# A change to a kernel

A Trainium2 kernel in raw Bass. Each change is traced through the code before it is run; then its result is given, and at the end why.

## The inputs

From the reference program:

~~~python
kernel_name = 'mk_vit_tower_d1_tok_img768_r4_ecd18a'
~~~

The reference program's inputs, by name, type and shape:

~~~text
x: float32 [2, 32, 128, 128]
L0_tok_conv_w: float32 [128, 32, 8, 8]
L0_tok_conv_b: float32 [128]
L0_tok_ln1_g: float32 [2, 128]
L0_tok_ln1_b: float32 [2, 128]
L0_tok_qkv_w: float32 [2, 128, 1536]
L0_tok_out_w: float32 [2, 512, 128]
L0_tok_out_b: float32 [2, 128]
L0_tok_ln2_g: float32 [2, 128]
L0_tok_ln2_b: float32 [2, 128]
L0_tok_ff1_w: float32 [2, 128, 512]
L0_tok_ff1_b: float32 [2, 512]
L0_tok_ff2_w: float32 [2, 512, 128]
L0_tok_ff2_b: float32 [2, 128]
L0_tok_lnf_g: float32 [128]
L0_tok_lnf_b: float32 [128]
L0_tok_head_w: float32 [128, 192]
L0_tok_head_b: float32 [192]
L0_attn_W_qkv: float32 [192, 576]
L0_attn_W_out: float32 [192, 192]
L0_attn_b_out: float32 [192]
L0_ffn_w_fc: float32 [768, 192]
L0_ffn_b_fc: float32 [768]
L0_ffn_w_proj: float32 [192, 768]
L0_ffn_b_proj: float32 [192]
L0_ffn_alpha_e: float32 [3]
L0_ffn_alpha_r: float32 [3]
~~~

## The kernel

This version passes the check below. Parts that the changes do not touch are left out, as marked.

~~~python
from contextlib import ExitStack
import numpy as np
import concourse.bass as bass
from concourse import mybir
F32 = mybir.dt.float32
F32R = mybir.dt.float32r
ALU = mybir.AluOpType
ACT = mybir.ActivationFunctionType
AX_X = mybir.AxisListType.X
P = 128
IMAGES, LAYERS = 2, 2
CHANNELS, SIDE, PATCH = 32, 128, 8
TOKENS = (SIDE // PATCH) ** 2
TILES = TOKENS // P
D = 128
KCONV = CHANNELS * PATCH * PATCH // P
HEADS, DH = 8, 64
INNER = HEADS * DH
PAIRS = INNER // P
FF = 512
FC = FF // P
E = 192
EC = 96
ECH = E // EC
H3, D3 = 12, 16
HMAX = 768
HC = HMAX // P
# ... lines 28 to 30 left out
HSEG, ESEG = HMAX // SEG, E // SEG
EPS_LN, EPS_Z = 1e-5, 1e-6
STEPS = IMAGES * LAYERS
COL = {}
# ... lines 35 to 44 left out
def build(nc, small, embed0, patches1, qkv_w, rest_w, rows, mix, fc_w, proj_w, head_w, aqkv_w, aout_w, out):
    with ExitStack() as ctx:
        def sb(name, shape, dt=F32):
            return ctx.enter_context(nc.sbuf_tensor(name, shape, dt))
        def sem(name):
            return ctx.enter_context(nc.semaphore(name))
        def sems(name):
            return [sem(f"{name}{i}") for i in range(IMAGES)]
# ... lines 53 to 57 left out
        ident = small_sb[:, 0:P]
        headmask = small_sb[0:EC, P:P + EC]
        def col(name, n=0, parts=P):
            at = P + EC + COL[name][0] + n
            return small_sb[0:parts, at:at + 1]
# ... lines 63 to 71 left out
        qkvw_parts = [parts(f"qkvw{l}", [P, 3 * INNER]) for l in range(LAYERS)]
        ff1w_parts = [parts(f"ff1w{l}", [P, FF]) for l in range(LAYERS)]
        aqkvw_parts = parts("aqkvw", [EC, ECH, 3 * E])
# ... lines 75 to 99 left out
        def ff2w(l, c):
            at = PAIRS * D + FF + c * D
# ... lines 102 to 106 left out
        hb = per_image("hb", [P, TILES, E])
# ... lines 108 to 111 left out
        xn = per_image("xn", [P, TILES, E])
        yT = per_image("yT", [P, TOKENS])
        yT_hi, yT_lo = (list(z) for z in zip(*(parts(f"yT{i}", [P, TOKENS]) for i in range(IMAGES))))
        yT3_hi, yT3_lo = (list(z) for z in zip(*(parts(f"yT3_{i}", [EC, ECH, TOKENS]) for i in range(IMAGES))))
        nkmax = per_image("nkmax", [P, PAIRS])
        kexp = shared("kexp", [P, PAIRS, TOKENS])
        ksum = per_image("ksum", [P, PAIRS])
        rksum = per_image("rksum", [P, PAIRS])
        ktok = shared("ktok", [P, TILES, INNER])
        vtok = shared("vtok", [P, TILES, INNER])
        nqmax = per_image("nqmax", [P, TILES, HEADS])
        q = shared("q", [P, TILES, INNER])
        qsum = per_image("qsum", [P, TILES, HEADS])
        rqsum = per_image("rqsum", [P, TILES, HEADS])
        qn = shared("qn", [P, TILES, INNER])
        qT = shared("qT", [P, TILES, INNER])
        ctxbd = shared("ctxbd", [P, PAIRS, P])
        cw = shared("cw", [P, PAIRS, D])
        hid = shared("hid", [P, FC, TOKENS])
# ... lines 131 to 136 left out
        hid3 = [patches1_sb[:, HC * i:HC * (i + 1), :] for i in range(IMAGES)]
        kv3 = per_image("kv3", [EC, ECH, EC])
# ... lines 139 to 141 left out
        qzT3 = per_image("qzT3", [EC, ECH, TOKENS])
        cw3 = per_image("cw3", [EC, ECH, E])
        outs = per_image("outs", [P, TILES, E])
# ... lines 145 to 150 stand in the diff
            + [f"qkv{l}" for l in range(LAYERS)] + [f"rest{l}" for l in range(LAYERS)])}
        consts_set = sem("consts_set")
        zeroed = sem("zeroed")
        alpha_ready = sem("alpha_ready")
        mix_psum = sem("mix_psum")
        mix_copied = sem("mix_copied")
        split_hi, split_lo = ({n: sem(f"{n}_{part}") for n in ("qkv0", "qkv1", "ff1_0", "ff1_1", "aqkv", "fc")}
                              for part in ("hi", "lo"))
        fc_mixed = sem("fc_mixed")
        mixed_weights = sem("mixed_weights")
        conv_done, embT_ready, emb_turned, x_ready = (sems(n) for n in ("conv_done", "embT_ready", "emb_turned", "x_ready"))
        stats_done, mv_done, var_ready, rstd_ready, xn_ready, turned, yT_ready, yT_hi_ready, yT_lo_ready = (
            sems(n) for n in ("stats_done", "mv_done", "var_ready", "rstd_ready", "xn_ready", "turned", "yT_ready",
                              "yT_hi_ready", "yT_lo_ready"))
# ... lines 165 to 170 stand in the diff
        q_turned, qT_ready, ctx_done, ctxbd_ready, cw_done, rksum_ready, cw_ready, att_done = (
            sems(n) for n in ("q_turned", "qT_ready", "ctx_done", "ctxbd_ready", "cw_done", "rksum_ready",
                              "cw_ready", "att_done"))
        x_mid, ff1_done, hid_ready, ff2_done, x_new = (
            sems(n) for n in ("x_mid", "ff1_done", "hid_ready", "ff2_done", "x_new"))
        h_ready, hb_ready, h2_ready, outs_ready, stored = (
            sems(n) for n in ("h_ready", "hb_ready", "h2_ready", "outs_ready", "stored"))
        head_done, qk3_done, v3_done, qk3m_ready, qk3e_ready, qk3_ready, v3_ready = (
            sem(n) for n in ("head_done", "qk3_done", "v3_done", "qk3m_ready", "qk3e_ready", "qk3_ready", "v3_ready"))
        kv3_done, kv3_ready, ksum3_ready, qks3_ready, den3_sum, den3_ready, z3_ready, qz3_ready = (
            sem(n) for n in ("kv3_done", "kv3_ready", "ksum3_ready", "qks3_ready", "den3_sum", "den3_ready",
                             "z3_ready", "qz3_ready"))
        cw3_done, cw3_ready, qz3_turned, qzT3_ready, out3_done, fc_done, hid3_ready, proj_done = (
            sem(n) for n in ("cw3_done", "cw3_ready", "qz3_turned", "qzT3_ready", "out3_done", "fc_done",
                             "hid3_ready", "proj_done"))
        def LN1(l):
            return 2 * l
        def LN2(l):
            return 2 * l + 1
        LNF, LN3, LN4 = 2 * LAYERS, 2 * LAYERS + 1, 2 * LAYERS + 2
        block = ctx.enter_context(nc.Block())
        @block.sync
        def _(sp):
            sp.dma_start(small_sb[:], small).then_inc(loaded["small"], 16)
            per = KCONV // CONV_PIECES
            half = KCONV // 2
            for j in range(CONV_PIECES):
                sp.dma_start(embed_sb[:, j * per:(j + 1) * per, :],
                             embed0[:, j * per:(j + 1) * per, :]).then_inc(loaded[f"embed{j}"], 16)
                if j == 0:
                    sp.dma_start(mix_sb[:], mix).then_inc(loaded["mix"], 16)
            sp.dma_start(patches1_sb[:, 0:half, :], patches1[:, 0:half, :]).then_inc(loaded["patches1a"], 16)
            sp.dma_start(qkvw[0][:], qkv_w[0]).then_inc(loaded["qkv0"], 16)
            sp.dma_start(patches1_sb[:, half:, :], patches1[:, half:, :]).then_inc(loaded["patches1b"], 16)
            sp.dma_start(restw[0][:], rest_w[0]).then_inc(loaded["rest0"], 16)
            sp.dma_start(rows_sb[:], rows.to_broadcast([P, NROW])).then_inc(loaded["rows"], 16)
            sp.dma_start(projw_raw[:], proj_w).then_inc(loaded["proj"], 16)
            sp.dma_start(restw[1][:], rest_w[1]).then_inc(loaded["rest1"], 16)
            sp.dma_start(headw[:], head_w).then_inc(loaded["head"], 16)
            sp.dma_start(aoutw[:], aout_w).then_inc(loaded["aout"], 16)
            sp.wait_ge(conv_done[0], 1)
            sp.wait_ge(conv_done[1], 1)
            sp.dma_start(qkvw[1], qkv_w[1]).then_inc(loaded["qkv1"], 16)
# ... lines 214 to 235 stand in the diff
                        pe.wait_ge(loaded[f"embed{c // (KCONV // CONV_PIECES)}"], 16)
                    if i == 1 and c % (KCONV // 2) == 0:
                        pe.wait_ge(loaded["patches1a" if c == 0 else "patches1b"], 16)
                    rhs = embed_sb[:, c, D:] if i == 0 else patches1_sb[:, c, :]
                    mm = nc.tensor.matmul(dst[:, 0:TOKENS], embed_sb[:, c, 0:D], rhs,
# ... lines 241 to 243 left out
            def embedding_to_tokens(i, dst):
                pe.wait_ge(embT_ready[i], 1)
                for t in range(TILES):
                    mm = nc.tensor.transpose(dst[:, t * D:(t + 1) * D], embT[i][:, t * P:(t + 1) * P], ident)
                mm.then_inc(emb_turned[i], 1)
            def turn_norm(i, n, dst):
                pe.wait_ge(xn_ready[i], n + 1)
                for t in range(TILES):
                    if n <= LNF:
                        mm = nc.tensor.transpose(dst[:, t * P:(t + 1) * P], xn[i][:, t, 0:D], ident)
                    else:
                        for c in range(ECH):
                            at = c * TOKENS + t * P
                            mm = nc.tensor.transpose(dst[0:EC, at:at + P], xn[i][:, t, c * EC:(c + 1) * EC], ident)
                mm.then_inc(turned[i], 1)
# ... lines 259 to 284 stand in the diff
                    for c in range(PAIRS):
                        mm = nc.tensor.transpose(KB[t][:, c * P:(c + 1) * P], kexp[i][:, c, t * P:(t + 1) * P], ident)
                    mm.then_inc(k_turned[i], 1)
# ... lines 288 to 303 left out
            def turn_q(l, i):
                for t in range(TILES):
                    pe.wait_ge(qn_ready[i], TILES * l + t + 1)
                    for c in range(PAIRS):
                        mm = nc.tensor.transpose(QB[t][:, c * P:(c + 1) * P], qn[i][:, t, c * P:(c + 1) * P], ident)
# ... lines 309 to 315 left out
                                          cw[i][:, c, :], start=(c == 0), stop=(c == PAIRS - 1))
                if t == TILES - 1:
                    mm.then_inc(att_done[i], 1)
# ... lines 319 to 330 stand in the diff
                pe.wait_ge(hid_ready[i], FC * (l + 1))
                for t in range(TILES):
                    for c in range(FC):
                        mm = nc.tensor.matmul(SB_[:, t * D:(t + 1) * D], hid[i][:, c, t * P:(t + 1) * P],
                                              ff2w(l, c), start=(c == 0), stop=(c == FC - 1))
                mm.then_inc(ff2_done[i], 1)
            def mix_masks():
                pe.wait_ge(loaded["mix"], 16)
                pe.wait_ge(alpha_ready, 3)
                for c in range(ECH):
                    nc.tensor.matmul(SB_[0:EC, c * HSEG:(c + 1) * HSEG], alpha_mask_e[:, c * EC:(c + 1) * EC],
                                     mask_hseg, start=True, stop=True)
                for c in range(HC):
                    at = 64 + c * (ESEG + 1)
                    nc.tensor.matmul(SB_[:, at:at + ESEG + 1], mask_h[:, c * P:(c + 1) * P], alpha_eseg[:],
                                     start=True, stop=True)
                nc.tensor.matmul(SB_[:, 128:128 + E], alpha[:], mask_e, start=True, stop=True).then_inc(mix_psum, 1)
            def head(i):
                pe.wait_ge(loaded["head"], 16)
                pe.wait_ge(yT_ready[i], LNF + 1)
                if i:
                    pe.wait_ge(kv3_ready, 1)
                for t in range(TILES):
                    mm = nc.tensor.matmul(KB[0][:, t * E:(t + 1) * E], yT[i][:, t * P:(t + 1) * P], headw[:],
                                          start=True, stop=True)
                mm.then_inc(head_done, 1)
# ... lines 357 to 367 stand in the diff
                    pe.wait_ge(h2_ready[0], 1)
# ... lines 369 to 375 stand in the diff
                    mm = nc.tensor.matmul(KB[1][:, 0:E], ones[:], qk3[i][:, t, E:2 * E],
                                          start=(t == 0), stop=(t == TILES - 1))
                mm.then_inc(kv3_done, 1)
                pe.wait_ge(v3_ready, TILES * i + TILES)
                for c in range(ECH):
                    for t in range(TILES):
                        mm = nc.tensor.matmul(KB[0][0:EC, c * EC:(c + 1) * EC], v3[i][:, t, c * EC:(c + 1) * EC],
                                              qk3[i][:, t, E + c * EC:E + (c + 1) * EC],
                                              start=(t == 0), stop=(t == TILES - 1))
                mm.then_inc(kv3_done, 1)
            def context_out3(i):
                pe.wait_ge(loaded["aout"], 16)
                pe.wait_ge(kv3_ready, i + 1)
                for c in range(ECH):
                    mm = nc.tensor.matmul(VB[0][0:EC, c * E:(c + 1) * E], kv3[i][:, c, :], aoutw[:, c, :],
                                          start=True, stop=True)
                mm.then_inc(cw3_done, 1)
            def turn_q3(i):
                pe.wait_ge(qz3_ready, i + 1)
                for t in range(TILES):
                    for c in range(ECH):
                        at = c * TOKENS + t * P
                        mm = nc.tensor.transpose(QB[0][0:EC, at:at + P], qz3[i][:, t, c * EC:(c + 1) * EC], ident)
                mm.then_inc(qz3_turned, 1)
            def attend3(i):
                pe.wait_ge(cw3_ready, i + 1)
                pe.wait_ge(qzT3_ready, i + 1)
                for t in range(TILES):
                    for c in range(ECH):
                        mm = nc.tensor.matmul(VB[1][:, t * E:(t + 1) * E], qzT3[i][:, c, t * P:(t + 1) * P],
                                              cw3[i][:, c, :], start=(c == 0), stop=(c == ECH - 1))
                mm.then_inc(out3_done, 1)
            def fc3(i, g):
# ... lines 409 to 432 stand in the diff
            conv(0, KB[0])
            mix_masks()
            embedding_to_tokens(0, KB[1])
            conv(1, QB[0], 0, half)
            turn_norm(0, LN1(0), CB)
            for s in range(STEPS):
                l, i = divmod(s, IMAGES)
                lp, ip = divmod(s - 1, IMAGES)
                if s == 0:
                    conv(1, QB[0], half, KCONV)
# ... lines 443 to 445 left out
                qkv_q(l, i)
                if s:
                    turn_norm(ip, LN2(lp), SB_)
# ... lines 449 to 457 stand in the diff
                context_out(l, i)
                turn_q(l, i)
                attend(l, i, 0)
                turn_norm(1 - i, LN1((s + 1) // 2), CB)
                attend(l, i, 1)
            head(0)
            turn_norm(1, LN2(1), SB_)
            ff1(1, 1)
            turn_norm(0, LN3, KB[1])
            ff2(1, 1)
            qkv3(0)
            turn_norm(1, LNF, CB)
            context3(0)
            head(1)
            context_out3(0)
            turn_q3(0)
            attend3(0)
            turn_norm(1, LN3, KB[1])
            qkv3(1)
            turn_norm(0, LN4, SB_)
            context3(1)
            context_out3(1)
            fc3(0, 0)
            fc3(0, 1)
            turn_q3(1)
            attend3(1)
            fc3(0, 2)
# ... lines 485 to 492 stand in the diff
        def _(dve):
            def norm_stats(i, n, src, width, ready, count):
                dve.wait_ge(ready, count)
                for t in range(TILES):
                    nc.vector.bn_stats(stats[i][:, t, :], src[:, t, 0:width]).then_inc(stats_done[i], 1)
# ... lines 498 to 501 left out
                nc.vector.tensor_scalar(var[i][:], mv[i][:, :, 1], EPS_LN, None, ALU.add).then_inc(var_ready[i], 1)
            def norm_apply(i, n, src, width):
                dve.wait_ge(rstd_ready[i], n + 1)
                for t in range(TILES):
                    last = nc.vector.tensor_scalar(xn[i][:, t, 0:width], src[:, t, 0:width], mv[i][:, t, 0:1],
                                                   rstd[i][:, t:t + 1], ALU.subtract, ALU.mult)
                last.then_inc(xn_ready[i], 1)
# ... lines 509 to 525 stand in the diff
            def weight_low_part(name, n, raw, hi, lo):
                dve.wait_ge(split_hi[name], n)
                nc.vector.tensor_tensor(lo, raw, hi.bitcast(F32), ALU.subtract).then_inc(split_lo[name], 1)
            def x_from_embedding(i, bankof):
                dve.wait_ge(emb_turned[i], 1)
                nc.vector.tensor_copy(x[i][:].rearrange("p t d -> p (t d)"),
                                      bankof[:, 0:TILES * D]).then_inc(x_ready[i], 1)
            def k_max(l, i):
                for b in range(2):
                    dve.wait_ge(k_done[i], 2 * l + b + 1)
                    nc.vector.tensor_reduce(nkmax[i][:, 2 * b:2 * b + 2],
                                            KB[b][:].rearrange("p (c t) -> p c t", c=2), AX_X, ALU.max,
                                            negate=True).then_inc(nkmax_ready[i], 1)
            def q_max(l, i, t):
                dve.wait_ge(q_done[i], TILES * l + t + 1)
                nc.vector.tensor_reduce(nqmax[i][:, t, :], QB[t][:].rearrange("p (h d) -> p h d", h=HEADS),
                                        AX_X, ALU.max, negate=True).then_inc(nqmax_ready[i], 1)
            def q_shift(l, i, t):
                dve.wait_ge(nqmax_ready[i], TILES * l + t + 1)
                nc.vector.tensor_tensor(q[i][:, t, :].rearrange("p (h d) -> p h d", h=HEADS),
                                        QB[t][:].rearrange("p (h d) -> p h d", h=HEADS),
                                        nqmax[i][:, t, :].unsqueeze(2).to_broadcast([P, HEADS, DH]),
                                        ALU.add).then_inc(qsub_ready[i], 1)
            def q_sum(l, i, t):
                dve.wait_ge(qexp_ready[i], TILES * l + t + 1)
                nc.vector.tensor_reduce(qsum[i][:, t, :], q[i][:, t, :].rearrange("p (h d) -> p h d", h=HEADS),
                                        AX_X, ALU.add).then_inc(qsum_ready[i], 1)
# ... lines 553 to 555 left out
            def k_to_sbuf(l, i, t):
                dve.wait_ge(k_turned[i], TILES * l + 1)
                nc.vector.tensor_copy(ktok[i][:, t, :], KB[t][:]).then_inc(ktok_ready[i], 1)
# ... lines 559 to 561 left out
            def context_scaled(l, i):
                dve.wait_ge(cw_done[i], l + 1)
                dve.wait_ge(rksum_ready[i], l + 1)
                nc.vector.scalar_tensor_tensor(out=cw[i][:], in0=VB[1][:].rearrange("p (c d) -> p c d", c=PAIRS),
                                               scalar=DH ** -0.5, in1=rksum[i][:].unsqueeze(2).to_broadcast([P, PAIRS, D]),
                                               op0=ALU.mult, op1=ALU.mult).then_inc(cw_ready[i], 1)
            def add_attention(l, i):
                dve.wait_ge(att_done[i], l + 1)
                dve.wait_ge(xb_ready[i], 2 * l + 1)
                nc.vector.tensor_tensor(x[i][:].rearrange("p t d -> p (t d)"), VB[0][:, 0:TILES * D],
                                        xb[i][:].rearrange("p t d -> p (t d)"), ALU.add).then_inc(x_mid[i], 1)
            def add_ff(l, i):
                dve.wait_ge(ff2_done[i], l + 1)
                dve.wait_ge(xb_ready[i], 2 * l + 2)
                nc.vector.tensor_tensor(x[i][:].rearrange("p t d -> p (t d)"), SB_[:, 0:TILES * D],
                                        xb[i][:].rearrange("p t d -> p (t d)"), ALU.add).then_inc(x_new[i], 1)
            def bias_row(name):
                return rows_sb[:, ROW[name]:ROW[name] + E].unsqueeze(1).to_broadcast([P, TILES, E])
            def h_from_head(i):
                dve.wait_ge(head_done, i + 1)
                dve.wait_ge(loaded["rows"], 16)
                nc.vector.tensor_tensor(h[i][:], KB[0][:, 0:TILES * E].rearrange("p (t e) -> p t e", t=TILES),
                                        bias_row("head_b"), ALU.add).then_inc(h_ready[i], 1)
            def phi3_min(i, t):
                dve.wait_ge(qk3_done, TILES * i + t + 1)
                nc.vector.tensor_scalar(qk3m[i][:, t, :], QB[t][:, 0:2 * E], 0.0, None,
                                        ALU.min).then_inc(qk3m_ready, 1)
            def phi3_sum(i, t):
                dve.wait_ge(qk3e_ready, TILES * i + t + 1)
                nc.vector.scalar_tensor_tensor(out=qk3[i][:, t, :], in0=QB[t][:, 0:2 * E], scalar=0.0,
                                               in1=qk3e[i][:, t, :], op0=ALU.max, op1=ALU.add).then_inc(qk3_ready, 1)
            def k3_sums(i):
                dve.wait_ge(kv3_done, 2 * i + 1)
                nc.vector.tensor_scalar(ksum3[i][:], KB[1][:, 0:E], 1.0, None, ALU.add).then_inc(ksum3_ready, 1)
                dve.wait_ge(ksum3_ready, i + 1)
                nc.vector.tensor_tensor(qks3[i], qk3[i][:, :, 0:E],
                                        ksum3[i][:].unsqueeze(1).to_broadcast([P, TILES, E]),
                                        ALU.mult).then_inc(qks3_ready, 1)
                dve.wait_ge(qks3_ready, i + 1)
                nc.vector.tensor_reduce(den3[i][:],
                                        qks3[i].rearrange("p t (h d) -> p t h d", d=D3),
                                        AX_X, ALU.add).then_inc(den3_sum, 1)
                dve.wait_ge(den3_sum, i + 1)
                nc.vector.tensor_scalar(den3[i][:], den3[i][:], EPS_Z, None, ALU.add).then_inc(den3_ready, 1)
            def z3_apply(i):
# ... lines 607 to 609 left out
                nc.vector.tensor_tensor(qz3[i].rearrange("p t (h d) -> p t h d", d=D3), qk3_q(i),
                                        z3[i][:].unsqueeze(3).to_broadcast([P, TILES, H3, D3]), ALU.mult).then_inc(qz3_ready, 1)
            def qk3_q(i):
                return qk3[i][:, :, 0:E].rearrange("p t (h d) -> p t h d", d=D3)
            def kv3_masked(i):
                dve.wait_ge(kv3_done, 2 * i + 2)
# ... lines 616 to 635 stand in the diff
            dve.wait_ge(loaded["mix"], 16)
            dve.wait_ge(consts_set, 1)
            nc.vector.tensor_scalar(alpha[:], ones[0:MIX, :], alpha_e, alpha_r, ALU.mult, ALU.mult).then_inc(alpha_ready, 1)
            nc.vector.tensor_scalar(alpha_mask_e[:], mask_e, alpha_e, alpha_r, ALU.mult, ALU.mult).then_inc(alpha_ready, 1)
            nc.vector.tensor_scalar(alpha_eseg[:, 0:ESEG], mask_eseg, alpha_e, alpha_r, ALU.mult, ALU.mult)
            nc.vector.tensor_scalar(alpha_eseg[:, ESEG:], ones[0:MIX, 0:1], alpha_e, alpha_r,
                                    ALU.mult, ALU.mult).then_inc(alpha_ready, 1)
            x_from_embedding(0, KB[1])
            norm_stats(0, LN1(0), x[0], D, x_ready[0], 1)
            for n, third in enumerate((1, 0, 2)):
                at = slice(third * INNER, (third + 1) * INNER)
# ... lines 647 to 653 stand in the diff
                lp, ip = divmod(s - 1, IMAGES)
                if s:
                    add_attention(lp, ip)
                    norm_stats(ip, LN2(lp), x[ip], D, x_mid[ip], lp + 1)
                k_max(l, i)
                if s:
                    norm_apply(ip, LN2(lp), x[ip], D)
                q_max(l, i, 0)
# ... lines 662 to 677 stand in the diff
                q_inverse_sum(l, i, 1)
                if s:
                    add_ff(lp, ip)
                    norm_stats(ip, LN1(lp + 1), x[ip], D, x_new[ip], lp + 1)
                else:
                    norm_stats(1, LN1(0), x[1], D, x_ready[1], 1)
                context_scaled(l, i)
                norm_apply(1 - i, LN1((s + 1) // 2), x[1 - i], D)
                last = s == STEPS - 1
# ... lines 687 to 693 stand in the diff
            h_from_head(0)
# ... lines 695 to 701 stand in the diff
            add_ff(1, 1)
            norm_stats(1, LNF, x[1], D, x_new[1], LAYERS)
            for t in range(TILES):
                phi3_min(0, t)
            norm_apply(1, LNF, x[1], D)
            norm_out(1, LNF, CB, col("lnf_g"), col("lnf_b"))
            for t in range(TILES):
                phi3_sum(0, t)
            kv3_masked(0)
            k3_sums(0)
            h_from_head(1)
# ... lines 713 to 719 stand in the diff
            for t in range(TILES):
                phi3_min(1, t)
            norm_apply(0, LN4, h[0], E)
            for t in range(TILES):
                phi3_sum(1, t)
            norm_out3(0, LN4, SB_)
# ... lines 726 to 732 stand in the diff
            add_ff3(0)
            norm_out3(1, LN4, SB_)
            add_ff3(1)
        @block.scalar
        def _(act):
            def embedding_bias(i, bankof):
                act.wait_ge(conv_done[i], 1)
                nc.scalar.activation(embT[i][:], bankof[:, 0:TOKENS], ACT.Identity,
                                     bias=col("conv_b")).then_inc(embT_ready[i], 1)
            def copy_masks():
                act.wait_ge(mix_psum, 1)
                nc.scalar.activation(fc_mix[:].rearrange("p c s -> p (c s)"), SB_[0:EC, 0:ECH * HSEG],
                                     ACT.Copy).then_inc(mix_copied, 1)
# ... lines 746 to 751 stand in the diff
                for c in range(PAIRS):
                    act.wait_ge(nkmax_ready[i], 2 * l + c // 2 + 1)
                    nc.scalar.activation(kexp[i][:, c, :], KB[c // 2][:, (c % 2) * TOKENS:(c % 2 + 1) * TOKENS],
                                         ACT.Exp, bias=nkmax[i][:, c:c + 1],
# ... lines 756 to 759 left out
            def v_to_sbuf(l, i, t):
                act.wait_ge(v_done[i], TILES * l + t + 1)
                nc.scalar.activation(vtok[i][:, t, :], VB[t][:], ACT.Copy).then_inc(vtok_ready[i], 1)
            def k_to_sbuf(l, i, t):
                act.wait_ge(k_turned[i], TILES * l + t + 1)
                nc.scalar.activation(ktok[i][:, t, :], KB[t][:], ACT.Copy).then_inc(ktok_odd_ready[i], 1)
            def context_blocks(l, i):
                act.wait_ge(ctx_done[i], l + 1)
                act.wait_ge(zeroed, 1)
                for a in range(2):
                    src = VB[0][a * DH:(a + 1) * DH, :].rearrange("p (c d) -> p c d", c=PAIRS)
                    nc.scalar.activation(ctxbd[i][a * DH:(a + 1) * DH, :, a * DH:(a + 1) * DH],
                                         src[:, :, a * DH:(a + 1) * DH], ACT.Copy).then_inc(ctxbd_ready[i], 1)
            def q_to_sbuf(l, i, t):
                act.wait_ge(q_turned[i], TILES * l + t + 1)
                nc.scalar.activation(qT[i][:, t, :], QB[t][:], ACT.Copy).then_inc(qT_ready[i], 1)
            def gelu(l, i):
                for c in range(FC):
                    act.wait_ge(ff1_done[i], 2 * l + c // 2 + 1)
                    src = (SB_ if c < 2 else CB)
                    nc.scalar.activation(hid[i][:, c, :], src[:, (c % 2) * TOKENS:(c % 2 + 1) * TOKENS], ACT.Gelu,
                                         bias=col("ff1_b", l * FC + c)).then_inc(hid_ready[i], 1)
# ... lines 782 to 784 left out
            def v3_to_sbuf(i):
                for t in range(TILES):
                    act.wait_ge(v3_done, TILES * i + t + 1)
                    nc.scalar.activation(v3[i][:, t, :], VB[t][:, 0:E], ACT.Copy).then_inc(v3_ready, 1)
            def context3_to_sbuf(i):
                act.wait_ge(cw3_done, i + 1)
                nc.scalar.activation(cw3[i][:].rearrange("p c e -> p (c e)"), VB[0][0:EC, 0:ECH * E],
                                     ACT.Copy).then_inc(cw3_ready, 1)
            def gelu3(i, first, last):
# ... lines 794 to 800 stand in the diff
            embedding_bias(0, KB[0])
            copy_masks()
            act.wait_ge(loaded["qkv0"], 16)
# ... lines 804 to 824 stand in the diff
                if s == 0:
                    act.wait_ge(loaded["qkv1"], 16)
                    for third in (1, 0, 2):
                        at = slice(third * INNER, (third + 1) * INNER)
                        weight_high_part("qkv1", qkvw[1][:, at], qkvw_parts[1][0][:, at])
                if s == 2:
                    act.wait_ge(loaded["aqkv"], 16)
                    weight_high_part("aqkv", aqkvw, aqkvw_parts[0][:])
# ... lines 833 to 849 stand in the diff
            def rsqrt(i, n):
                pool.wait_ge(var_ready[i], n + 1)
                nc.gpsimd.tensor_tensor(rstd[i][:], var[i][:], minus_half[:], ALU.pow).then_inc(rstd_ready[i], 1)
            def add_bias(i, name, l, ready, count):
                pool.wait_ge(loaded["rows"], 16)
                pool.wait_ge(ready, count)
                at = ROW[name] + l * D
                nc.gpsimd.tensor_tensor(xb[i][:], x[i][:], rows_sb[:, at:at + D].unsqueeze(1).to_broadcast([P, TILES, D]),
                                        ALU.add).then_inc(xb_ready[i], 1)
            def normalise_q(l, i, t):
                pool.wait_ge(rqsum_ready[i], TILES * l + t + 1)
                nc.gpsimd.tensor_tensor(qn[i][:, t, :].rearrange("p (h d) -> p h d", h=HEADS),
                                        q[i][:, t, :].rearrange("p (h d) -> p h d", h=HEADS),
                                        rqsum[i][:, t, :].unsqueeze(2).to_broadcast([P, HEADS, DH]),
                                        ALU.mult).then_inc(qn_ready[i], 1)
            def add_bias3(i, which, row, ready):
                pool.wait_ge(ready, 1)
                nc.gpsimd.tensor_tensor(hb[i][:], h[i][:], row.unsqueeze(1).to_broadcast([P, TILES, E]),
                                        ALU.add).then_inc(hb_ready[i], 1)
            def mix_biases():
                pool.wait_ge(mix_copied, 3)
                pool.wait_ge(loaded["rows"], 16)
                b_fc = small_sb[:, P + EC + COL["b_fc"][0]:P + EC + COL["b_fc"][0] + HC]
                nc.gpsimd.tensor_tensor(fcb[:], proj_mix[:, :, ESEG], b_fc, ALU.mult)
                nc.gpsimd.tensor_tensor(projb[:], projb[:], rows_sb[:, ROW["b_proj"]:ROW["b_proj"] + E],
                                        ALU.mult).then_inc(mixed_weights, 1)
            def mix_fc():
                pool.wait_ge(loaded["fc"], 16)
                for c in range(ECH):
                    view = fcw[:, c, :].rearrange("p (s n) -> p s n", n=SEG)
                    last = nc.gpsimd.tensor_tensor(view, view, fc_mix[:, c, :].unsqueeze(2).to_broadcast([EC, HSEG, SEG]),
                                                   ALU.mult)
                last.then_inc(fc_mixed, 1)
            def mix_proj():
                pool.wait_ge(loaded["proj"], 16)
                for c in range(HC):
# ... lines 886 to 890 left out
            def weight_low_part(name, n, raw, hi, lo):
                pool.wait_ge(split_hi[name], n)
                nc.gpsimd.tensor_tensor(lo, raw, hi.bitcast(F32), ALU.subtract).then_inc(split_lo[name], 1)
# ... lines 894 to 896 left out
            def third(w, n):
                at = (1, 0, 2)[n] * INNER
# ... lines 899 to 901 left out
            for s in range(STEPS):
                l, i = divmod(s, IMAGES)
                lp, ip = divmod(s - 1, IMAGES)
# ... lines 905 to 987 left out
~~~

## The check

Each version is built for the chip and then run in the instruction-level simulator with its race detector on. The run must end, and the outputs must be finite and agree with the reference within bounds. A version can fail by a data race, a semaphore race, a deadlock, NaN or inf, wrong values, a read of memory that it has not written, or a refusal by the build. The simulator fills memory that was never written with NaN and refuses most reads of bytes that still belong to an earlier tile.

## Change 1, to the kernel above

~~~diff
--- before.py
+++ after.py
@@ -145,6 +145,7 @@
         bank = [ctx.enter_context(nc.psum_tensor(f"bank{i}", [P, 512], F32)) for i in range(8)]
         KB, QB, VB = bank[0:2], bank[2:4], bank[4:6]
         SB_, CB = bank[6], bank[7]
+        FB = [CB, KB[0], KB[1]]
         loaded = {n: sem(f"loaded_{n}") for n in (
             ["small", "mix", "rows", "fc", "proj", "head", "aqkv", "aout", "patches1a", "patches1b"]
             + [f"embed{j}" for j in range(CONV_PIECES)]
@@ -165,6 +166,7 @@
         xb_ready, k_done, nkmax_ready, kexp_ready, k_turned, ktok_ready, ktok_odd_ready = (
             sems(n) for n in ("xb_ready", "k_done", "nkmax_ready", "kexp_ready", "k_turned", "ktok_ready",
                               "ktok_odd_ready"))
+        yT3_hi0_ready = sem("yT3_hi0_ready")
         v_done, vtok_ready, q_done, nqmax_ready, qsub_ready, qexp_ready, qsum_ready, rqsum_ready, qn_ready = (
             sems(n) for n in ("v_done", "vtok_ready", "q_done", "nqmax_ready", "qsub_ready", "qexp_ready",
                               "qsum_ready", "rqsum_ready", "qn_ready"))
@@ -214,22 +216,25 @@
             sp.dma_start(aqkvw, aqkv_w).then_inc(loaded["aqkv"], 16)
             sp.dma_start(fcw_raw, fc_w).then_inc(loaded["fc"], 16)
             for i in range(IMAGES):
-                sp.wait_ge(outs_ready[i], 1)
-                sp.dma_start(out[i], outs[i][:]).then_inc(stored[i], 16)
+                for t in range(TILES):
+                    sp.wait_ge(outs_ready[i], t + 1)
+                    sp.dma_start(out[i, :, t, :], outs[i][:, t, :]).then_inc(stored[i], 16)
             for i in range(IMAGES):
-                sp.wait_ge(stored[i], 16)
+                sp.wait_ge(stored[i], 16 * TILES)
         @block.tensor
         def _(pe):
-            def split_product(order, dst, left, right, chunks):
+            def split_product(order, dst, left, right, chunks, low):
                 for k, (a, b) in enumerate(order):
+                    if k == len(order) - 1:
+                        pe.wait_ge(*low)
                     for n in range(chunks):
                         mm = nc.tensor.matmul(dst, left(a, n), right(b, n), start=(k == 0 and n == 0),
                                               stop=(k == len(order) - 1 and n == chunks - 1))
                 return mm
-            def weight_left(dst, left, right, chunks=1):
-                return split_product([(0, 0), (1, 0), (0, 1)], dst, left, right, chunks)
-            def weight_right(dst, left, right, chunks=1):
-                return split_product([(0, 0), (0, 1), (1, 0)], dst, left, right, chunks)
+            def weight_left(dst, left, right, low, chunks=1):
+                return split_product([(0, 0), (1, 0), (0, 1)], dst, left, right, chunks, low)
+            def weight_right(dst, left, right, low, chunks=1):
+                return split_product([(0, 0), (0, 1), (1, 0)], dst, left, right, chunks, low)
             def conv(i, dst, first=0, last=KCONV):
                 for c in range(first, last):
                     if i == 0 and c % (KCONV // CONV_PIECES) == 0:
@@ -259,26 +264,28 @@
             def qkv_k(l, i):
                 pe.wait_ge(split_lo[f"qkv{l}"], 1)
                 pe.wait_ge(yT_hi_ready[i], LN1(l) + 1)
-                pe.wait_ge(yT_lo_ready[i], LN1(l) + 1)
                 for b in range(2):
                     for c in range(2):
                         at = INNER + (2 * b + c) * P
                         mm = weight_left(KB[b][:, c * TOKENS:(c + 1) * TOKENS],
                                          lambda part, n: qkvw_parts[l][part][:, at:at + P],
-                                         lambda part, n: (yT_hi, yT_lo)[part][i][:])
+                                         lambda part, n: (yT_hi, yT_lo)[part][i][:],
+                                         (yT_lo_ready[i], LN1(l) + 1))
                     mm.then_inc(k_done[i], 1)
             def qkv_q(l, i):
                 pe.wait_ge(split_lo[f"qkv{l}"], 2)
                 for t in range(TILES):
                     weight_right(QB[t][:], lambda part, n: (yT_hi, yT_lo)[part][i][:, t * P:(t + 1) * P],
-                                 lambda part, n: qkvw_parts[l][part][:, 0:INNER]).then_inc(q_done[i], 1)
+                                 lambda part, n: qkvw_parts[l][part][:, 0:INNER],
+                                 (yT_lo_ready[i], LN1(l) + 1)).then_inc(q_done[i], 1)
             def qkv_v(l, i):
                 pe.wait_ge(split_lo[f"qkv{l}"], 3)
                 if l or i:
                     pe.wait_ge(x_mid[1 - i], l + i)
                 for t in range(TILES):
                     weight_right(VB[t][:], lambda part, n: (yT_hi, yT_lo)[part][i][:, t * P:(t + 1) * P],
-                                 lambda part, n: qkvw_parts[l][part][:, 2 * INNER:3 * INNER]).then_inc(v_done[i], 1)
+                                 lambda part, n: qkvw_parts[l][part][:, 2 * INNER:3 * INNER],
+                                 (yT_lo_ready[i], LN1(l) + 1)).then_inc(v_done[i], 1)
             def turn_k(l, i):
                 pe.wait_ge(kexp_ready[i], PAIRS * (l + 1))
                 for t in range(TILES):
@@ -319,12 +326,13 @@
             def ff1(l, i):
                 pe.wait_ge(split_lo[f"ff1_{l}"], 1)
                 pe.wait_ge(yT_hi_ready[i], LN2(l) + 1)
-                pe.wait_ge(yT_lo_ready[i], LN2(l) + 1)
+                pe.wait_ge(yT_ready[i], LN2(l) + 1)
                 for c in range(FC):
                     dst = (SB_ if c < 2 else CB)
                     mm = weight_left(dst[:, (c % 2) * TOKENS:(c % 2 + 1) * TOKENS],
                                      lambda part, n: ff1w_parts[l][part][:, c * P:(c + 1) * P],
-                                     lambda part, n: (yT_hi, yT_lo)[part][i][:])
+                                     lambda part, n: (yT_hi, yT_lo)[part][i][:],
+                                     (yT_lo_ready[i], LN2(l) + 1))
                     if c % 2:
                         mm.then_inc(ff1_done[i], 1)
             def ff2(l, i):
@@ -357,11 +365,12 @@
             def qkv3(i):
                 pe.wait_ge(split_lo["aqkv"], 1)
                 pe.wait_ge(yT_hi_ready[i], LN3)
-                pe.wait_ge(yT_lo_ready[i], LN3)
+                pe.wait_ge(yT3_hi0_ready, i + 1)
                 for t in range(TILES):
                     weight_right(QB[t][:, 0:2 * E],
                                  lambda part, c: (yT3_hi, yT3_lo)[part][i][:, c, t * P:(t + 1) * P],
-                                 lambda part, c: aqkvw_parts[part][:, c, 0:2 * E], ECH).then_inc(qk3_done, 1)
+                                 lambda part, c: aqkvw_parts[part][:, c, 0:2 * E],
+                                 (yT_lo_ready[i], LN3), ECH).then_inc(qk3_done, 1)
                 if i == 0:
                     pe.wait_ge(x_mid[1], LAYERS)
                 else:
@@ -369,7 +378,8 @@
                 for t in range(TILES):
                     weight_right(VB[t][:, 0:E],
                                  lambda part, c: (yT3_hi, yT3_lo)[part][i][:, c, t * P:(t + 1) * P],
-                                 lambda part, c: aqkvw_parts[part][:, c, 2 * E:3 * E], ECH).then_inc(v3_done, 1)
+                                 lambda part, c: aqkvw_parts[part][:, c, 2 * E:3 * E],
+                                 (yT_lo_ready[i], LN3), ECH).then_inc(v3_done, 1)
             def context3(i):
                 pe.wait_ge(qk3_ready, TILES * i + TILES)
                 for t in range(TILES):
@@ -409,24 +419,26 @@
                 if g == 0:
                     pe.wait_ge(split_lo["fc"], ECH)
                     pe.wait_ge(yT_hi_ready[i], LN4)
-                    pe.wait_ge(yT_lo_ready[i], LN4)
-                if g == 2:
-                    pe.wait_ge(hid3_ready, HC * i + 2)
-                dst = (SB_, CB, SB_)[g]
+                    pe.wait_ge(yT3_hi0_ready, IMAGES + i + 1)
+                dst = FB[g]
                 for j in range(2):
                     hc = 2 * g + j
                     mm = weight_left(dst[:, j * TOKENS:(j + 1) * TOKENS],
                                      lambda part, c: fcw_parts[part][:, c, hc * P:(hc + 1) * P],
-                                     lambda part, c: (yT3_hi, yT3_lo)[part][i][:, c, :], ECH)
+                                     lambda part, c: (yT3_hi, yT3_lo)[part][i][:, c, :],
+                                     (yT_lo_ready[i], LN4), ECH)
                 mm.then_inc(fc_done, 1)
             def proj3(i):
                 pe.wait_ge(mixed_weights, 2)
-                pe.wait_ge(hid3_ready, HC * i + HC)
-                for t in range(TILES):
-                    for c in range(HC):
-                        mm = nc.tensor.matmul(CB[:, t * E:(t + 1) * E], hid3[i][:, c, t * P:(t + 1) * P],
+                if i:
+                    pe.wait_ge(outs_ready[0], TILES)
+                for c in range(HC):
+                    pe.wait_ge(hid3_ready, HC * i + c + 1)
+                    for t in range(TILES):
+                        mm = nc.tensor.matmul(QB[t][:, 0:E], hid3[i][:, c, t * P:(t + 1) * P],
                                               projw[:, c, :], start=(c == 0), stop=(c == HC - 1))
-                mm.then_inc(proj_done, 1)
+                        if c == HC - 1:
+                            mm.then_inc(proj_done, 1)
             half = KCONV // 2
             pe.wait_ge(loaded["small"], 16)
             pe.wait_ge(consts_set, 1)
@@ -449,9 +461,9 @@
                 else:
                     embedding_to_tokens(1, CB)
                 qkv_v(l, i)
+                turn_k(l, i)
                 if s:
                     ff1(lp, ip)
-                turn_k(l, i)
                 context(l, i)
                 if s:
                     ff2(lp, ip)
@@ -485,8 +497,6 @@
             proj3(0)
             turn_norm(1, LN4, SB_)
             for g in range(3):
-                if g == 1:
-                    pe.wait_ge(outs_ready[0], 1)
                 fc3(1, g)
             proj3(1)
         @block.vector
@@ -509,17 +519,16 @@
             def norm_out(i, n, bankof, g, b):
                 dve.wait_ge(turned[i], n + 1)
                 nc.vector.tensor_scalar(yT[i][:], bankof[:, 0:TOKENS], g, b, ALU.mult, ALU.add).then_inc(yT_ready[i], 1)
-            def norm_out_hi(i, n):
+            def norm_out_lo(i, n):
                 dve.wait_ge(yT_ready[i], n + 1)
-                nc.vector.tensor_copy(yT_hi[i][:], yT[i][:]).then_inc(yT_hi_ready[i], 1)
-            def norm_out_lo(i, n):
                 dve.wait_ge(yT_hi_ready[i], n + 1)
                 nc.vector.tensor_tensor(yT_lo[i][:], yT[i][:], yT_hi[i][:].bitcast(F32),
                                         ALU.subtract).then_inc(yT_lo_ready[i], 1)
             def norm_out3(i, n, bankof):
                 dve.wait_ge(turned[i], n + 1)
                 src = bankof[0:EC, 0:ECH * TOKENS].rearrange("p (c t) -> p c t", c=ECH)
-                nc.vector.tensor_copy(yT3_hi[i][:], src).then_inc(yT_hi_ready[i], 1)
+                nc.vector.tensor_copy(yT3_hi[i][:, 0, :], src[:, 0, :]).then_inc(yT3_hi0_ready, 1)
+                dve.wait_ge(yT3_hi0_ready, IMAGES * (n - LN3) + i + 1)
                 dve.wait_ge(yT_hi_ready[i], n)
                 nc.vector.tensor_tensor(yT3_lo[i][:], src, yT3_hi[i][:].bitcast(F32),
                                         ALU.subtract).then_inc(yT_lo_ready[i], 1)
@@ -616,20 +625,17 @@
                 nc.vector.tensor_tensor(kv3[i][:], KB[0][0:EC, 0:ECH * EC].rearrange("p (c e) -> p c e", c=ECH),
                                         headmask.unsqueeze(1).to_broadcast([EC, ECH, EC]),
                                         ALU.mult).then_inc(kv3_ready, 1)
-            def q3_to_sbuf(i):
-                dve.wait_ge(qz3_turned, i + 1)
-                nc.vector.tensor_copy(qzT3[i][:].rearrange("p c t -> p (c t)"),
-                                      QB[0][0:EC, 0:ECH * TOKENS]).then_inc(qzT3_ready, 1)
             def add_attention3(i):
                 dve.wait_ge(out3_done, i + 1)
                 dve.wait_ge(hb_ready[i], 1)
                 nc.vector.tensor_tensor(h[i][:].rearrange("p t e -> p (t e)"), VB[1][:, 0:TILES * E],
                                         hb[i][:].rearrange("p t e -> p (t e)"), ALU.add).then_inc(h2_ready[i], 1)
             def add_ff3(i):
-                dve.wait_ge(proj_done, i + 1)
                 dve.wait_ge(hb_ready[i], 2)
-                nc.vector.tensor_tensor(outs[i][:].rearrange("p t e -> p (t e)"), CB[:, 0:TILES * E],
-                                        hb[i][:].rearrange("p t e -> p (t e)"), ALU.add).then_inc(outs_ready[i], 1)
+                for t in range(TILES):
+                    dve.wait_ge(proj_done, TILES * i + t + 1)
+                    nc.vector.tensor_tensor(outs[i][:, t, :], QB[t][:, 0:E], hb[i][:, t, :],
+                                            ALU.add).then_inc(outs_ready[i], 1)
             nc.vector.memset(ones[:], 1.0).then_inc(consts_set, 1)
             nc.vector.memset(minus_half[:], -0.5).then_inc(consts_set, 1)
             nc.vector.memset(ctxbd[0][:], 0.0).then_inc(zeroed, 1)
@@ -647,7 +653,6 @@
                 weight_low_part("qkv0", n + 1, qkvw[0][:, at], qkvw_parts[0][0][:, at], qkvw_parts[0][1][:, at])
             norm_apply(0, LN1(0), x[0], D)
             norm_out(0, LN1(0), CB, col("ln1_g", 0), col("ln1_b", 0))
-            norm_out_hi(0, LN1(0))
             norm_out_lo(0, LN1(0))
             for s in range(STEPS):
                 l, i = divmod(s, IMAGES)
@@ -662,16 +667,14 @@
                 if s:
                     norm_out(ip, LN2(lp), SB_, col("ln2_g", lp), col("ln2_b", lp))
                 q_shift(l, i, 0)
-                if s:
-                    norm_out_hi(ip, LN2(lp))
                 q_max(l, i, 1)
                 if s:
                     norm_out_lo(ip, LN2(lp))
                 q_shift(l, i, 1)
                 if s == 0:
                     x_from_embedding(1, CB)
+                k_to_sbuf(l, i, 0)
                 q_sum(l, i, 0)
-                k_to_sbuf(l, i, 0)
                 q_inverse_sum(l, i, 0)
                 q_sum(l, i, 1)
                 k_inverse_sum(l, i)
@@ -687,7 +690,6 @@
                 g, b = ("lnf_g", "lnf_b") if last else ("ln1_g", "ln1_b")
                 norm_out(1 - i, LN1((s + 1) // 2), CB, col(g, (s + 1) // 2 % LAYERS), col(b, (s + 1) // 2 % LAYERS))
                 if not last:
-                    norm_out_hi(1 - i, LN1((s + 1) // 2))
                     norm_out_lo(1 - i, LN1((s + 1) // 2))
             add_attention(1, 1)
             norm_stats(1, LN2(1), x[1], D, x_mid[1], LAYERS)
@@ -695,7 +697,6 @@
             norm_stats(0, LN3, h[0], E, h_ready[0], 1)
             norm_apply(1, LN2(1), x[1], D)
             norm_out(1, LN2(1), SB_, col("ln2_g", 1), col("ln2_b", 1))
-            norm_out_hi(1, LN2(1))
             norm_out_lo(1, LN2(1))
             norm_apply(0, LN3, h[0], E)
             norm_out3(0, LN3, KB[1])
@@ -713,7 +714,6 @@
             norm_stats(1, LN3, h[1], E, h_ready[1], 1)
             z3_apply(0)
             norm_apply(1, LN3, h[1], E)
-            q3_to_sbuf(0)
             norm_out3(1, LN3, KB[1])
             add_attention3(0)
             norm_stats(0, LN4, h[0], E, h2_ready[0], 1)
@@ -726,7 +726,6 @@
             kv3_masked(1)
             k3_sums(1)
             z3_apply(1)
-            q3_to_sbuf(1)
             add_attention3(1)
             norm_stats(1, LN4, h[1], E, h2_ready[1], 1)
             norm_apply(1, LN4, h[1], E)
@@ -746,6 +745,18 @@
                 nc.scalar.activation(proj_mix[:].rearrange("p c s -> p (c s)"), SB_[:, 64:64 + HC * (ESEG + 1)],
                                      ACT.Copy).then_inc(mix_copied, 1)
                 nc.scalar.activation(projb[:], SB_[:, 128:128 + E], ACT.Copy).then_inc(mix_copied, 1)
+            def norm_out_hi(i, n, bankof, g, b):
+                act.wait_ge(turned[i], n + 1)
+                nc.scalar.activation(yT_hi[i][:], bankof[:, 0:TOKENS], ACT.Identity, bias=b,
+                                     scale=g).then_inc(yT_hi_ready[i], 1)
+            def norm_out3_hi1(i, n, bankof):
+                act.wait_ge(turned[i], n + 1)
+                nc.scalar.activation(yT3_hi[i][:, 1, :], bankof[0:EC, TOKENS:2 * TOKENS],
+                                     ACT.Copy).then_inc(yT_hi_ready[i], 1)
+            def q3_to_sbuf(i):
+                act.wait_ge(qz3_turned, i + 1)
+                nc.scalar.activation(qzT3[i][:].rearrange("p c t -> p (c t)"),
+                                     QB[0][0:EC, 0:ECH * TOKENS], ACT.Copy).then_inc(qzT3_ready, 1)
             def weight_high_part(name, raw, hi):
                 nc.scalar.activation(hi, raw, ACT.Copy).then_inc(split_hi[name], 1)
             def k_exp(l, i):
@@ -794,7 +805,7 @@
                 act.wait_ge(mixed_weights, 1)
                 for hc in range(first, last):
                     act.wait_ge(fc_done, HC // 2 * i + hc // 2 + 1)
-                    src = (SB_, CB, SB_)[hc // 2]
+                    src = FB[hc // 2]
                     nc.scalar.activation(hid3[i][:, hc, :], src[:, (hc % 2) * TOKENS:(hc % 2 + 1) * TOKENS],
                                          ACT.Gelu_apprx_tanh, bias=fcb[:, hc:hc + 1]).then_inc(hid3_ready, 1)
             act.wait_ge(loaded["small"], 16)
@@ -804,21 +815,26 @@
             for third in (1, 0, 2):
                 at = slice(third * INNER, (third + 1) * INNER)
                 weight_high_part("qkv0", qkvw[0][:, at], qkvw_parts[0][0][:, at])
+            norm_out_hi(0, LN1(0), CB, col("ln1_g", 0), col("ln1_b", 0))
             embedding_bias(1, QB[0])
             for s in range(STEPS):
                 l, i = divmod(s, IMAGES)
                 lp, ip = divmod(s - 1, IMAGES)
                 k_exp(l, i)
+                if s:
+                    norm_out_hi(ip, LN2(lp), SB_, col("ln2_g", lp), col("ln2_b", lp))
                 q_exp(l, i, 0)
                 for t in range(TILES):
                     v_to_sbuf(l, i, t)
+                k_to_sbuf(l, i, 1)
                 q_exp(l, i, 1)
-                k_to_sbuf(l, i, 1)
                 if s:
                     gelu(lp, ip)
                 context_blocks(l, i)
                 for t in range(TILES):
                     q_to_sbuf(l, i, t)
+                if s < STEPS - 1:
+                    norm_out_hi(1 - i, LN1((s + 1) // 2), CB, col("ln1_g", (s + 1) // 2), col("ln1_b", (s + 1) // 2))
                 if s < LAYERS:
                     act.wait_ge(loaded[f"rest{s}"], 16)
                     weight_high_part(f"ff1_{s}", ff1w_all(s), ff1w_parts[s][0][:])
@@ -833,17 +849,24 @@
                     act.wait_ge(fc_mixed, 1)
                     for c in range(ECH):
                         weight_high_part("fc", fcw[:, c, :], fcw_parts[0][:, c, :])
+            norm_out_hi(1, LN2(1), SB_, col("ln2_g", 1), col("ln2_b", 1))
             gelu(1, 1)
+            norm_out3_hi1(0, LN3, KB[1])
             for t in range(TILES):
                 phi3_exp(0, t)
             v3_to_sbuf(0)
             context3_to_sbuf(0)
+            q3_to_sbuf(0)
+            norm_out3_hi1(1, LN3, KB[1])
             for t in range(TILES):
                 phi3_exp(1, t)
             v3_to_sbuf(1)
+            norm_out3_hi1(0, LN4, SB_)
             context3_to_sbuf(1)
             gelu3(0, 0, 4)
+            q3_to_sbuf(1)
             gelu3(0, 4, HC)
+            norm_out3_hi1(1, LN4, SB_)
             gelu3(1, 0, HC)
         @block.gpsimd
         def _(pool):
~~~

### Trace

1. Hunks in order.
- `FB = [CB, KB[0], KB[1]]`: new banks for fc3 and gelu3.
- New semaphore `yT3_hi0_ready`.
- Stores per tile; `outs_ready` now counts to 2, `stored` to 32. `split_product` waits on `low` before its third term.
- qkv_k, qkv_q, qkv_v, ff1, qkv3, fc3: the `yT_lo_ready` wait moves inside the product; ff1 gains `yT_ready`; qkv3 and fc3 gain `yT3_hi0_ready`.
- fc3 writes `FB[g]` and loses its `hid3_ready` wait; proj3 writes `QB[t]`, `proj_done` counts per tile.
- PE order: `turn_k` before `ff1`; `outs_ready[0]` wait before fc3(1, 1) removed.
- Vector: `norm_out_hi` removed, `norm_out_lo` waits on both semaphores, `norm_out3` copies only chunk 0, `q3_to_sbuf` removed, `add_ff3` per tile from `QB[t]`, `k_to_sbuf` before `q_sum`.
- Scalar: new `norm_out_hi`, `norm_out3_hi1`, `q3_to_sbuf`, reading PSUM; gelu3 reads `FB`; `k_to_sbuf` before `q_exp(l, i, 1)`.

2. First trip, bank CB. PE: `turn_norm(0, LN1(0), CB)` writes `CB[:, 0:256]` and raises `turned[0]` to 1.
Vector `norm_out`: `dve.wait_ge(turned[i], n + 1)`, then `tensor_scalar(yT[i][:], bankof[:, 0:TOKENS], ...)` reads CB columns 0:256 on 128 partitions.
Scalar `norm_out_hi`: `act.wait_ge(turned[i], n + 1)`, then `activation(yT_hi[i][:], bankof[:, 0:TOKENS], ...)` reads the same columns.
Does anything order the two reads? Scalar's earlier waits are `loaded["small"]`, `conv_done[0]`, `mix_psum`, `loaded["qkv0"]`; none is raised by `norm_out`. Vector's earlier waits include `split_hi["qkv0"]` at 3, which Scalar raises before `norm_out_hi`, so it says nothing about that instruction. `dve.wait_ge(yT_hi_ready[i], n + 1)` comes after the read, in `norm_out_lo`. One increment releases both readers.
The Trainium skill, "PSUM — Partial Sum Buffer", states that two different engines on one bank and quadrant at once raise a collision, a ScalarE read against a VectorE read included, on the same or on disjoint columns. Here all four quadrants of bank 7 are shared. This is an unordered PSUM bank conflict on the very first norm.

3. The same pair on later trips. s = 1: `turned[0]` reaches 2, `norm_out(0, LN2(0), SB_, ...)` and `norm_out_hi(0, LN2(0), SB_, ...)` both read bank 6. Scalar stands behind `k_exp` (`nkmax_ready`), which Vector raises before `norm_out`; no wait joins the two reads. At the tail `norm_out3(0, LN3, KB[1])` reads `src[:, 0, :]` while `norm_out3_hi1` reads `bankof[0:EC, TOKENS:2 * TOKENS]`: disjoint columns, same bank, partitions 0 to 95, both released by `turned[0]` at 6. The conflict repeats for every moved copy.

4. Do later PE writes to these banks wait for both readers? At s = 0 `embedding_to_tokens(1, CB)` follows qkv_k, whose `low` wait on `yT_lo_ready[0]` at 1 comes from `norm_out_lo`, behind `yT_ready` and `yT_hi_ready`. Both reads are complete by then. In ff1 the first matmul into `SB_` precedes the `low` wait, but `pe.wait_ge(yT_hi_ready[i], LN2(l) + 1)` and the new `pe.wait_ge(yT_ready[i], LN2(l) + 1)` cover both readers. The call of qkv_k itself lies in omitted lines 443 to 445.

5. Counts. `yT_hi_ready[i]` rises once per norm for n = 0 to 3, giving 4. LNF adds none: Scalar has `if s < STEPS - 1`, and only `norm_out(1, LNF, ...)` exists for image 1. LN3 = 5 and LN4 = 6 then give 5 and 6, matching `wait_ge(yT_hi_ready[i], LN3)` and `LN4`. `yT3_hi0_ready` rises in Vector order (0, LN3), (1, LN3), (0, LN4), (1, LN4): 1, 2, 3, 4, equal to `IMAGES * (n - LN3) + i + 1`, to `i + 1` in qkv3 and to `IMAGES + i + 1` in fc3. Each semaphore keeps a single incrementing engine.

6. Is the low part read early? Order `[(0, 0), (1, 0), (0, 1)]` for weight_left has the activation on the right, low in the third term; `[(0, 0), (0, 1), (1, 0)]` for weight_right has it on the left, again third. The wait at `k == 2` sits directly before it.

7. Deadlock in the loop? Scalar at s = 1: `k_exp` needs `k_max`, then `norm_out_hi` needs `turned[0]` = 2, which PE issues after `qkv_q` once `norm_apply` is done; Vector issues that after `k_max`. Vector `norm_out_lo` then proceeds. `turn_k` needs only `kexp_ready`; ff1 needs hi and lo, both ahead of the two `k_to_sbuf`. The end-of-step `norm_out_hi` follows `q_to_sbuf`, and PE does `turn_q`, `attend(l, i, 0)`, `turn_norm` in that order. No cycle in the printed lines; `context` and `attend` waits are partly omitted.

8. Deadlock in the tail? Scalar: `norm_out3_hi1(0, LN4)` needs `turn_norm(0, LN4, SB_)`, which follows `qkv3(1)`, fed by the earlier `norm_out3_hi1(1, LN3)`. `gelu3(0, 0, 4)` needs `fc_done` 2, issued before `turn_q3(1)`; `q3_to_sbuf(1)` frees `attend3(1)`; `fc3(0, 2)` then frees `gelu3(0, 4, HC)`. `proj3(1)` needs `outs_ready[0]` = 2 from `add_ff3(0)`, which needs only `proj3(0)`. All of these waits can be met.

9. New banks in fc3. fc3(0, 0) writes CB, last read by `norm_out(1, LNF, CB)`, which `head(1)` awaited. fc3(0, 1) writes KB[0], last read by `kv3_masked(1)`; `context_out3(1)` waited `kv3_ready` 2. fc3(0, 2) writes KB[1], last read by `k3_sums(1)`; `turn_q3(1)` waited `qz3_ready` 2, raised by `z3_apply(1)` later on Vector, whose inner waits are omitted. fc3(1, g) follows proj3(0), which waited `hid3_ready` up to 6. These hold.

10. proj3 into QB. Groups t = 0 and t = 1 interleave but sit in banks 2 and 3, so each `start` clears only its own bits. QB[0] was read by `q3_to_sbuf(1)`, awaited in `attend3(1)`; QB[1] by `phi3_sum(1, 1)`, awaited in `context3(1)`. `add_ff3` at t waits `proj_done` 1, 2 then 3, 4, each raised on the last matmul of that bank. proj3(1) waits for both reads. Stores wait 1 and 2, and the final 32 is the full total of two DMAs.

11. qkv3(1) overwrites QB[0] after `attend3(0)` waited `qzT3_ready` 1. ScalarE reading PSUM with pointer scale and bias is what an ACTIVATE takes; writing a high part by `activation` is the form of `weight_high_part`. `yT_lo = yT - yT_hi` absorbs any rounding difference between the engines, so values stay sound.

12. Weighing. Counts, write-after-read orders and wait chains close. The pair in step 2 does not: VectorE and ScalarE read bank 7 on the same `turned[0]` increment with no order, on every schedule, and the pattern recurs in step 3. The forecast is a PSUM bank conflict reported as a data race, first at `norm_out` and `norm_out_hi` for image 0, LN1(0), on CB.

Verdict before the run: it fails with a data race (chance of passing: 10 in 100).

### Result

The version failed with a data race.

~~~text
PsumBankConflict: PSUM bank conflict (core 0): Activation READ(bank7) and the earlier DVE READ(bank7) both use PSUM bank 7, partitions 0-31, and nothing orders them: the earlier instruction is DVE instruction #19 and engine Activation is only synchronized with DVE instructions through #18.
Prior Instruction I-919 : DVE TensorScalarPtr wait:S[turned0]>=1 out=[dt.float32@yT0_set:[[256, 128], [1, 256]]] in=[dt.float32@bank7_set:[[512, 128], [1, 256]], dt.float32@small_sb_set+225:[[249, 128], [1, 1]], dt.float32@small_sb_set+227:[[249, 128], [1, 1]]] op0=AluOpType.mult reverse0=False op1=AluOpType.add reverse1=False apply_transpose=False is_tensor_scalar_addr=False is_scalar_tensor_tensor=False is_tensor_tensor_scan=False negate_second_output=False  update:S[yT_ready0]++1
Current Instruction I-1352 : ACT Activation wait:S[turned0]>=1 out=[dt.float32r@yT0_hi_set:[[256, 128], [1, 256]]] in=[dt.float32@bank7_set:[[512, 128], [1, 256]], dt.float32@small_sb_set+227:[[249, 128], [1, 1]], dt.float32@small_sb_set+225:[[249, 128], [1, 1]], 0] func=ActivationFunctionType.Identity  update:S[yT_hi_ready0]++1
~~~

## Trying a fix

Steps 2 and 3 found this fault: DVE #19 (I-919, `norm_out`) and Activation I-1352 (`norm_out_hi`) read bank 7 on `turned0` at 1, with Activation synchronized only through #18. A repair must put every moved Scalar read behind its Vector partner, `norm_out3_hi1` included.

~~~diff
--- before.py
+++ after.py
@@ -748,8 +748,10 @@
             def norm_out_hi(i, n, bankof, g, b):
                 act.wait_ge(turned[i], n + 1)
+                act.wait_ge(yT_ready[i], n + 1)
                 nc.scalar.activation(yT_hi[i][:], bankof[:, 0:TOKENS], ACT.Identity, bias=b,
                                      scale=g).then_inc(yT_hi_ready[i], 1)
             def norm_out3_hi1(i, n, bankof):
                 act.wait_ge(turned[i], n + 1)
+                act.wait_ge(yT3_hi0_ready, IMAGES * (n - LN3) + i + 1)
                 nc.scalar.activation(yT3_hi[i][:, 1, :], bankof[0:EC, TOKENS:2 * TOKENS],
                                      ACT.Copy).then_inc(yT_hi_ready[i], 1)
~~~

`yT_ready` rises when `norm_out` completes, and `yT3_hi0_ready` when the chunk 0 copy does, so each Scalar read follows its Vector partner. The later subtraction in `norm_out3` already waits on `yT_hi_ready`. Both counts match the Vector order, and neither Vector instruction needs the Scalar read it now precedes, so no cycle arises. The remaining risk is a second fault in the moved banks or in left-out waits, which the first conflict hid. Chance of passing: 84 in 100.

The patched version passed the check.

The pass confirms that `norm_out_hi` and `norm_out3_hi1`, ordered behind their VectorE partners, build and give right values in the simulator; it was not run on a chip. The patch cures the fault and keeps both copies on ScalarE. It gives up the overlap of the paired reads. The sentence on what a repair must do is too strict and too wide: an order with the Vector read behind the Scalar read would also keep the two apart, and `q3_to_sbuf`, a moved Scalar read too, has no VectorE partner. The wait added in `norm_out3_hi1` was not tested alone.

## Why change 1 failed

The rule comes from the Trainium skill, "PSUM — Partial Sum Buffer": two engines on one bank and quadrant at once collide, read against read included. Before the change the high part was copied on VectorE from `yT` in SBUF, and `norm_out3` read both chunks on VectorE, so the banks had one reader there. By that page, if the reads overlap on a chip, it raises `PSUM_COLLISION` and the readers can get wrong data (not run).

The trace in hindsight. Step 2 decided it; the failing run bears out its pair, and step 3 rightly extends it to `norm_out3_hi1`. Three side remarks are false, and none bears on the verdict. Step 1 says that the `yT_lo_ready` wait moves inside the product in qkv_q and qkv_v, but those two had no such wait and gain one. Step 3 says that the conflict repeats for every moved copy, but `q3_to_sbuf` was moved too and is then the only reader of `QB[0]` until `attend3` has waited on `qzT3_ready`. Step 8 says that `add_ff3(0)` needs only `proj3(0)`, but it also waits for `hb_ready[0]` at 2. Step 4 rested on the omitted call of qkv_k and step 7 on the omitted waits of `context` and `attend`; the patched version ran to its end with those lines untouched, and no conflict or deadlock showed there. The repeats in step 3 were not run without the added waits.

To carry over. When a PSUM evacuation is split between VectorE and ScalarE, check whether both read the same bank and quadrant, and whether a wait orders one read after the other; waits on the producer alone do not. Reads need an order between the engines, or separate banks or quadrants, even on disjoint columns.
